# A change to a kernel

A Trainium2 kernel in Tile for eight cores. Each change is traced through the code before it is run; then its result is given, and at the end why.

## The inputs

From the reference program:

~~~python
kernel_name = 'mk_prb_d2_jaxref_r8_179cee'
~~~

The reference program's inputs, by name, type and shape, before any split over the cores:

~~~text
L0_attn_x: bfloat16 [4, 1024, 128]
L0_attn_w_kv_down: bfloat16 [128, 128]
L0_attn_w_kv_up: bfloat16 [128, 2048]
L0_attn_w_q: bfloat16 [128, 1024]
L0_attn_w_out: bfloat16 [1024, 128]
L0_ffn_w_gate: bfloat16 [352, 128]
L0_ffn_w_up: bfloat16 [352, 128]
L0_ffn_w_down: bfloat16 [128, 352]
L1_attn_wq: bfloat16 [128, 128]
L1_attn_bq: bfloat16 [128]
L1_attn_wk: bfloat16 [128, 128]
L1_attn_bk: bfloat16 [128]
L1_attn_wv: bfloat16 [128, 128]
L1_attn_bv: bfloat16 [128]
L1_attn_wo: bfloat16 [128, 128]
L1_attn_bo: bfloat16 [128]
L1_attn_rel_bias: bfloat16 [32, 16]
L1_ffn_W1: bfloat16 [512, 128]
L1_ffn_b1: bfloat16 [512]
L1_ffn_W2: bfloat16 [128, 512]
L1_ffn_b2: bfloat16 [128]
~~~

## The kernel

This version passes the check below. Parts that the changes do not touch are left out, as marked.

~~~python
import numpy as np
from concourse import bass, mybir
from concourse.libnrt import (
    PhysicalAddress,
    get_dma_mask_from_physical,
    logical_to_physical_core_id,
    TRN2_NUM_CORES_PER_NODE as NODE,
)
AF = mybir.ActivationFunctionType
ALU = mybir.AluOpType
AX = mybir.AxisListType
F32, F32R, F16, BF, U32, I32 = (mybir.dt.float32, mybir.dt.float32r, mybir.dt.float16, mybir.dt.bfloat16, mybir.dt.uint32, mybir.dt.int32)
GROUPS = [list(range(8))]
NEG = -1.0e30
S8 = float(np.sqrt(8.0))
EXPMASK = 0x7F800000
SHIFT = 25.0
RC_HI, RC_LO = 1e27, 1e-35
def input_shard_spec():
    b = ("core_a", "core_b")
    return {
        "L0_attn_x": (b, None, None),
        "L0_attn_w_q": (None, "hbm"),
        "L0_attn_w_out": ("hbm", None),
        "L0_ffn_w_gate": ("hbm", None),
        "L0_ffn_w_up": ("hbm", None),
        "L0_ffn_w_down": (None, "hbm"),
    }
def _phys(arm, rank):
    base = arm.logical - arm.logical % 8
    return logical_to_physical_core_id((base + rank) % NODE, arm.node_id_4, trn_type="TRN2")
def _route(arm, dst_rank):
    pd = _phys(arm, dst_rank)
    return dict(
        dma_engine_mask=get_dma_mask_from_physical(arm.pa.phys % NODE, pd),
        pid=PhysicalAddress.from_phys(pd).pnc,
        routing_id=arm.pa.rid,
    )
def _n_engines(arm, src, dst):
    return bin(get_dma_mask_from_physical(_phys(arm, src), _phys(arm, dst))).count("1")
def _buckets():
    r = np.arange(-127, 257)
    n = r
    nf = np.maximum(n, 1).astype(np.float32)
    large = 16 + (np.log(nf / np.float32(16)) / np.float32(np.log(8.0)) * np.float32(16)).astype(np.int32)
    large = np.minimum(large, 31)
    return np.maximum(np.where(n < 16, n, large), 0)
def kernel(tc, ins, outs):
    nc = tc.nc
    out = outs[0]
    mm = nc.tensor.matmul
    V, A, G = nc.vector, nc.scalar, nc.gpsimd
    import ml_dtypes
    eye = np.eye(128)
    kk, qq = np.meshgrid(np.arange(128), np.arange(128), indexing="ij")
# ... lines 56 to 96 left out
    with ExitStack() as es:
        cp = es.enter_context(tc.sbuf_pool(name="cp", bufs=1))
        wk2 = es.enter_context(tc.sbuf_pool(name="wk2", bufs=2))
        dr = es.enter_context(tc.tile_pool(name="dr", bufs=1, space=bass.MemoryType.DRAM))
        def T(shape, dt, name, tag=None):
            return cp.tile(shape, dt, name=name, tag=tag or name)
# ... lines 103 to 149 left out
        flip = T([128, 2, 128], F16, "flip")
# ... lines 151 to 188 left out
        def l1_zeros():
            for t in (twq, twk, qLt, kLt, qRt, kRt, *mpad):
                G.memset(t[:], 0.0)
            nc.sync.dma_start(out=qLt[0:5].rearrange("r a b c -> r (a b c)"), in_=c_qL[:, :])
            nc.sync.dma_start(out=kLt[0:5].rearrange("r a b c -> r (a b c)"), in_=c_kL[:, :])
            nc.sync.dma_start(out=qRt[0:5], in_=c_qR[bass.ds(h_s * 5, 5), :])
            nc.sync.dma_start(out=kRt[0:5], in_=c_kR[:, :])
        def l1_ones():
            G.memset(v1[:], 0.0)
            G.memset(v1[:, :, :, 8:9], 1.0)
        def ln_mv(src, n, nm):
            st = T([128, n, 6], F32, nm + "st")
            mv = T([128, n, 2], F32, nm + "mv")
            for t in range(n):
                V.bn_stats(out=st[:, t, :], in_=src(t))
                V.bn_aggr(out=mv[:, t, :], in_=st[:, t, :])
            return mv
        def ln_eps(mv, n, nm):
            v = T([128, n], F32, nm + "v")
            V.tensor_scalar(out=v[:], in0=mv[:, :, 1], scalar1=1e-5, scalar2=None, op0=ALU.add)
            return v
        def ln_rs(mv, n, nm):
            r = T([128, n], F32, nm + "r")
            G.tensor_tensor(out=r[:], in0=ln_eps(mv, n, nm)[:], in1=mhalf[:, 0:n], op=ALU.pow)
            return r
        def quant(x3, P, nb, out3, nm):
            bc = lambda ap: ap.unsqueeze(2).to_broadcast([P, nb, 16])
            sc = T([P, nb], F32, nm + "sc")
            y = wk2.tile([P, nb, 16], F32, tag="qy", name=nm + "y")
            def scale():
                am = T([P, nb], F32, nm + "am")
                V.tensor_reduce(out=am[:], in_=x3, axis=AX.X, op=ALU.max, apply_absolute_value=True)
                V.tensor_scalar(out=sc[:], in0=am[:], scalar1=float(np.float32(1.0 / 6.0)), scalar2=1e-12, op0=ALU.mult, op1=ALU.max)
                rc = T([P, nb], F32, nm + "rc")
                V.tensor_scalar(out=rc[:], in0=sc[:], scalar1=1.0 + 2.0**-22, scalar2=None, op0=ALU.mult)
                V.reciprocal(rc[:], rc[:])
                G.tensor_tensor(out=y[:], in0=x3, in1=bc(rc[:]), op=ALU.mult)
            def round_():
                K = wk2.tile([P, nb, 16], F32, tag="qK", name=nm + "K")
                V.tensor_scalar(out=K[:].bitcast(U32), in0=y[:].bitcast(U32), scalar1=EXPMASK, scalar2=None, op0=ALU.bitwise_and)
                V.tensor_scalar(out=K[:], in0=K[:], scalar1=1.0, scalar2=1.5 * 2.0**22, op0=ALU.max, op1=ALU.mult)
                V.tensor_tensor(out=y[:], in0=y[:], in1=K[:], op=ALU.add)
                V.tensor_tensor(out=y[:], in0=y[:], in1=K[:], op=ALU.subtract)
                G.tensor_tensor(out=out3, in0=y[:], in1=bc(sc[:]), op=ALU.mult)
            return scale, round_
        blk = lambda i: slice(128 * i, 128 * i + 128)
        def warm(o):
            n = o.shape[-1]
            mm(o, wt[:, 0:128], wt[:, 0:n], start=True, stop=True)
        with tc.collective(replica_groups=GROUPS, shared_outs=[rx[:], gat[:]], sems=6) as cc:
# ... lines 239 to 242 left out
            def big(name):
                return ps0.tile([128, 1024], F32, tag="st", bufs=3, name=name)
            def small(name, dt=F32, tag="m"):
                return ps0.tile([128, 512 if dt in (F32, F32R) else 1024], dt, tag=tag, bufs=1, name=name)
# ... lines 247 to 258 left out
            def norm0(ts, mv, r):
                for i, t in enumerate(ts):
                    last = V.tensor_scalar(out=xn16[:, t, :], in0=xb[:, t, :], scalar1=mv[:, i, 0:1], scalar2=r[:, i : i + 1], op0=ALU.subtract, op1=ALU.mult)
                return last
            def norm32(ts, mv, r):
                for i, t in enumerate(ts):
                    G.tensor_scalar(out=xn[:, t, :], in0=xb[:, t, :], scalar1=mv[:, i, 0:1], scalar2=r[:, i : i + 1], op0=ALU.subtract, op1=ALU.mult)
            def copy(eng, out, in_):
                (V.tensor_copy if eng is V else A.copy)(out=out, in_=in_)
            def front_t(t0, n):
                pt = small("pxT", F16)
                for i in range(n):
                    nc.tensor.transpose(pt[:, blk(i)], xn16[:, t0 + i, :], id16[:])
                A.copy(out=xnT[:, toks(t0, n)], in_=pt[:, 0 : 128 * n])
            def front_l(t0, n, eng, pre=0):
                p = small("plat", tag="m" if n == 4 else "po")
                for _ in range(pre):
                    warm(p[:, 0:512])
                mm(p[:, 0 : 128 * n], wkvd[:], xnT[:, toks(t0, n)], start=True, stop=True)
                copy(eng, latT[:, toks(t0, n)], p[:, 0 : 128 * n])
            def front_qk(dst, wsb, src, t0, n, c0, eng, scale=None):
                w = 128 if n == 1 else 512
                m = 512 // w if n == 1 else 2
                p = big("pqk")
                for d in range(m):
                    mm(p[:, w * d : w * d + 128 * n], wsb[:, blk(c0 + d)], src[:, toks(t0, n)], start=True, stop=True)
                o, i = dst[:, c0 : c0 + m, toks(t0, n)], p[:, 0 : w * m].rearrange("p (c n) -> p c n", c=m)[:, :, 0 : 128 * n]
                if scale:
                    A.mul(o, i, scale)
                else:
                    copy(eng, o, i)
            front_q = lambda t0, n, c0: front_qk(qT, wq0, xnT, t0, n, c0, A, 0.125)
            front_k = lambda t0, n, c0, eng: front_qk(kT, wkv[:, 0], latT, t0, n, c0, eng)
            def front_v(t, eng):
                p = big("pv")
                for d in range(2):
                    mm(p[:, half(d)], latT[:, blk(t + d)], wkv[:, 1, :], start=True, stop=True)
                copy(eng, v0[:, t : t + 2, :, 0:64], p[:].rearrange("p (t h d) -> p t h d", t=2, h=8))
            def rows(par):
                return slice(64 * par, 64 * par + 64)
            def normalise(j, po, k, hs):
                n = po.shape[1]
                V.reciprocal(rcs[:, j, k : k + n], po[:, :, 64])
                V.tensor_tensor(out=o16s[j][:].rearrange("p a b d -> p (a b) d")[:, hs, :], in0=po[:, :, 0:64], in1=rcs[:, j, k : k + n].unsqueeze(2).to_broadcast([128, n, 64]), op=ALU.mult)
            o16s = {}
            def true_banks(j, par):
                hs = [2 * c + par for c in range(4)]
                off = [(h, i) for h in hs for i in range(j)]
                return [[(h, j) for h in hs]] + [off[4 * b : 4 * b + 4] for b in range(len(off) // 4)]
            def true_max(j):
                mp = wk2.tile([128, 8, 8], F32, tag="mp", name="mp")
                for b in range(j + 1):
                    for par in range(2):
                        bl = true_banks(j, par)[b]
                        tl = big("s")
                        if b == 0:
                            mm(tl[:, 0:512], idbf, mskN.unsqueeze(1).to_broadcast([128, 4, 128]), start=True, stop=False)
                        for n, (h, i) in enumerate(bl):
                            mm(tl[:, blk(n)], qT[rows(par), h // 2, blk(j)], kT[rows(par), h // 2, blk(i)], start=(b > 0 and n == 0), stop=(n == 3))
                        t3 = tl[:, 0:512].rearrange("p (n k) -> p n k", n=4)
                        if b == 0:
                            V.tensor_reduce(out=mp[:, par::2, j], in_=t3, axis=AX.X, op=ALU.max)
                        else:
                            for n, (h, i) in enumerate(bl):
                                V.tensor_reduce(out=mp[:, h, i : i + 1], in_=tl[:, blk(n)], axis=AX.X, op=ALU.max)
                mg = mneg[j % 2]
                V.tensor_reduce(out=mg[:, 0:8], in_=mp[:, :, 0 : j + 1], axis=AX.X, op=ALU.max, negate=True)
                V.tensor_copy(mg[:, 64:72], mg[:, 0:8])
                return mg
            def true_scores(j, mt, par):
                pus = {}
                for b in range(j + 1):
                    bl = true_banks(j, par)[b]
                    tl = big("st")
                    if b == 0:
                        mm(tl[:, 0:512], idbf, mskT.unsqueeze(1).to_broadcast([128, 4, 128]), start=True, stop=False)
                    for n, (h, i) in enumerate(bl):
                        mm(tl[:, blk(n)], kT[rows(par), h // 2, blk(i)], qT[rows(par), h // 2, blk(j)], start=(b > 0 and n == 0), stop=False)
                    for n, (h, i) in enumerate(bl):
                        mm(tl[:, blk(n)], csel[rows(par), h, :], mt[rows(par), :], start=False, stop=(n == 3))
                    pu = wk2.tile([128, 512], BF, tag="put", name="put")
                    A.activation(pu[:], tl[:, 0:512], AF.Exp)
                    for n in range(4):
                        pus[bl[n]] = pu[:, blk(n)]
                return pus
            def true_values(j, par, pus, tag):
                if par == 0:
                    o16s[j] = wk2.tile([128, 2, 4, 64], F16, tag="o16", name="o16")
                po = big("po") if tag == "big" else small("po", tag=tag)
                po3 = po[:, 0:260].rearrange("p (h d) -> p h d", h=4)
                for c in range(4):
                    h = 2 * c + par
                    for i in range(j + 1):
                        mm(po3[:, c, :], pus[(h, i)], v0[:, i, h, :], start=(i == 0), stop=(i == j))
                normalise(j, po3, 4 * par, slice(par, 8, 2))
            def transpose_o(j, cs=range(4), tag="m"):
                p = small("poT", F16, tag=tag)
                for c in cs:
                    nc.tensor.transpose(p[:, blk(c)], o16s[j][:, c // 2, 2 * (c % 2) : 2 * (c % 2) + 2, :].rearrange("p a b -> p (a b)") , id16[:])
                sl = slice(128 * cs[0], 128 * cs[-1] + 128)
                V.tensor_copy(oT[:, j, sl], p[:, sl])
            mbig = T([128, 15, 128], BF, "mbig")
            def mask_table():
                G.memset(mbig[:, 0:7, :], 0.0)
                G.tensor_copy(mbig[:, 7, :], mskN)
                G.memset(mbig[:, 8:15, :], NEG)
            def true_pair(j, c):
                qf = wk2.tile([128, 128], F16, tag="qf", bufs=1, name="qf")
                V.tensor_copy(qf[:], qT[:, bass.ds(c, 1), bass.ds(128 * j, 128)].rearrange("p a b -> p (a b)"))
                kf = pp0.tile([128, 1024], F16, tag="pu", name="kf")
# ... lines 369 to 371 left out
                for par in range(2):
                    tl = big("stf")
                    for b in range(2):
                        mm(tl[:, half(b)], idbf, mbig[:, bass.ds(7 - j + 4 * b, 4), :].rearrange("p a b -> p (a b)"), start=True, stop=False)
                        mm(tl[:, half(b)], qf[rows(par), :], kf[rows(par), half(b)], start=False, stop=True)
                    nm = wk2.tile([128, 1], F32, tag="nmf", name="nmf")
                    V.tensor_reduce(out=nm[:], in_=tl[:], axis=AX.X, op=ALU.max, negate=True)
                    pu = pp0.tile([128, 1024], BF, tag="pu", name="puf")
                    A.activation(pu[:], tl[:], AF.Exp, bias=nm[:, 0:1])
                    pt = small("ptf", BF)
                    for i in range(8):
                        nc.tensor.transpose(pt[:, blk(i)], pu[:, blk(i)], idbf)
                    puT = pp0.tile([128, 1024], BF, tag="pu", name="putf")
                    V.tensor_copy(puT[:], pt[:])
                    for i in range(8):
                        mm(po3[:, par, :], puT[:, blk(i)], v0[:, i, bass.ds(2 * c + par, 1), :].rearrange("p a b -> p (a b)"), start=(i == 0), stop=(i == 7))
                rcf = wk2.tile([128, 2], F32, tag="rcf", name="rcf")
                V.reciprocal(rcf[:], po3[:, :, 64])
                of = wk2.tile([128, 2, 64], F16, tag="of", name="of")
# ... lines 391 to 394 left out
            def true_finish(j):
                pf = small("pff")
                for c in range(4):
                    mm(pf[:, 0:128], oT[:, bass.ds(j, 1), blk(c)].rearrange("p a b -> p (a b)"), wo0[:, c, :], start=(c == 0), stop=False)
                for a in range(2):
                    mm(pf[:, 0:128], hqT[:, a, bass.ds(128 * j, 128)], wdT[:, a, :], start=False, stop=(a == 1))
                V.tensor_copy(tx[:, bass.ds(j, 1), :].rearrange("p a b -> p (a b)"), pf[:, 0:128])
            pend = []
            pos = {}
            def unit(j, c):
                w = 128 * (j + 1)
                if j < 4:
                    t = big("st")
                    tl = [t[:, 512 * par : 512 * par + 512] for par in range(2)]
                else:
                    tl = [big("st")[:] for _ in range(2)]
                for _ in range(2 if j < 3 and j + c > 1 else j < 5):
                    warm(tl[0][:, 0:512])
                for i in range(j + 1):
                    for par in range(2):
                        mm(tl[par][:, blk(i)], kT[rows(par), c, blk(i)], qT[rows(par), c, blk(j)], start=(i % 4 == 0), stop=(i % 4 == 3 and i < j))
                for x in range(2):
                    for par in range(2):
                        mm(tl[par][:, blk(j)], cbf[rows(par), 3 * x, :], cbf[rows(par), 3 * x + 1, :], start=False, stop=(x == 1))
                pu = pp0.tile([128, 2, w], BF, tag="pu", name="pu")
                for par in range(2):
                    h = 2 * c + par
                    A.activation(pu[:, par, :], tl[par][:, 0:w], AF.Exp, bias=nb[:, h : h + 1])
                pend.append((j, c, pu))
            def drain(n=0):
                while len(pend) > n:
                    j, c, pu = pend.pop(0)
                    if c == 0:
                        o16s[j] = wk2.tile([128, 2, 4, 64], F16, tag="o16", name="o16")
                    if not pos:
                        pos[0] = small("ring", tag="po")
                    k = (4 * j + c) % 3
                    po3 = pos[0][:, 130 * k : 130 * k + 130].rearrange("p (h d) -> p h d", h=2)
                    for par in range(2):
                        h = 2 * c + par
                        for i in range(j + 1):
                            mm(po3[:, par, :], pu[:, par, blk(i)], v0[:, i, h, :], start=(i == 0), stop=(i == j))
                    normalise(j, po3, 2 * c, slice(2 * c, 2 * c + 2))
                    if c == 3:
                        late.append(j)
            late = []
            def attend(*todo):
                for j, c, *work in todo:
                    unit(j, c)
                    drain(1)
                    for w in work:
                        w()
                    if late and late[0] < j and c:
                        transpose_o(late.pop(0))
            def residual(sl):
                n = sl.stop - sl.start
                o = bass.ds(h_g * 4 + sl.start, n) if sl.start < 4 else bass.ds(sl.start - h_g * 4, n)
                G.tensor_tensor(out=xs[:, o, :], in0=xb[:, sl, :], in1=tx[:, sl, :], op=ALU.add)
            def finish_mm(pf, j, cs, ffn, first, last):
                todo = [(hqT[:, a, blk(j)], wdT[:, a, :]) for a in range(2) if ffn] + [(oT[:, j, blk(c)], wo0[:, c, :]) for c in cs]
                for n, (l, r) in enumerate(todo):
                    mm(pf, l, r, start=(first and n == 0), stop=(last and n == len(todo) - 1))
            def finish_out(pf, js):
                sl = slice(js[0], js[-1] + 1)
                V.tensor_copy(tx[:, sl, :], pf[:, 0 : 128 * len(js)].rearrange("p (a b) -> p a b", b=128))
                if js[-1] < 7:
                    residual(sl)
            def finish0(*js):
                pf = small("pf")
                for n, j in enumerate(js):
                    finish_mm(pf[:, blk(n)], j, range(4), True, True, True)
                finish_out(pf, js)
# ... lines 467 to 474 left out
            def ffn_wgt():
                p = small("pwg", F32R)
                for a in range(4):
                    nc.tensor.transpose(p[:, 88 * a : 88 * a + 88], wguq[:, a, :], id32r[0:88, 0:88])
                V.tensor_copy(wguT[:], p[:, 0:352])
            def ffn_wdt():
                p = small("pwd", F16)
                for a in range(2):
                    nc.tensor.transpose(p[0:88, blk(a)], wdq[:, 88 * a : 88 * a + 88], id16[:])
                V.tensor_copy(wdT[:], p[0:88, 0:256].rearrange("p (a b) -> p a b", a=2))
            hqT = T([88, 2, 1024], F16, "hqT")
            fx = {}
            def ffn_x(n):
                xq = fx["xq", n] = wk2.tile([128, 4, 128], F32R, tag="xq", bufs=1, name="xq")
                fx["qx", n] = quant(xn[:, 4 * n : 4 * n + 4, :].rearrange("p a (n s) -> p (a n) s", s=16), 128, 32, xq[:].rearrange("p a (n s) -> p (a n) s", s=16), f"qx{n}")
                fx["qx", n][0]()
            def ffn_xt(n):
                xqT = fx["xqT", n] = wk2.tile([128, 512], F32R, tag="xqT", bufs=1, name="xqT")
                p = small("pxq", F32R)
                for t in range(4):
                    nc.tensor.transpose(p[:, blk(t)], fx["xq", n][:, t, :], id32r[:])
                V.tensor_copy(xqT[:], p[:])
                fx["hid", n] = wk2.tile([128, 4, 176], F32, tag="hid", bufs=1, name="hid")
            def ffn_gu(n, t):
                xqT, hid = fx["xqT", n], fx["hid", n]
                p = big("pgu")
                p3 = p[:].rearrange("p (t n) -> p t n", t=2)
                for d in range(2):
                    mm(p3[:, d, 0:352], xqT[:, blk(t + d)], wguT[:], start=True, stop=True)
                th = wk2.tile([128, 2, 176], F32, tag="th", name="th")
                A.activation(th[:], p3[:, :, 0:176], AF.Tanh, scale=0.5)
                sg = wk2.tile([128, 2, 176], F32, tag="sg", name="sg")
                V.scalar_tensor_tensor(out=sg[:], in0=th[:], scalar=1.0, in1=p3[:, :, 0:176], op0=ALU.add, op1=ALU.mult)
                V.scalar_tensor_tensor(out=hid[:, t : t + 2, :], in0=sg[:], scalar=0.5, in1=p3[:, :, 176:352], op0=ALU.mult, op1=ALU.mult)
            def ffn_h(n):
                hq = fx["hq", n] = wk2.tile([128, 4, 176], F16, tag="hq", bufs=1, name="hq")
                fx["qh", n] = quant(fx["hid", n][:].rearrange("p a (n s) -> p (a n) s", s=16), 128, 44, hq[:].rearrange("p a (n s) -> p (a n) s", s=16), f"qh{n}")
                fx["qh", n][0]()
            def ffn_ht(n):
                p = small("phq", F16)
                for a in range(2):
                    for t in range(4):
                        nc.tensor.transpose(p[0:88, blk(4 * a + t)], fx["hq", n][:, t, 88 * a : 88 * a + 88], id16[:])
                V.tensor_copy(hqT[:, :, 512 * n : 512 * n + 512], p[0:88, :].rearrange("p (a n) -> p a n", a=2))
            wl1 = {}
            def l1_weights():
                p = small("pwl", BF)
                for n, nm in enumerate(("wq", "wk", "wv", "wo")):
                    nc.tensor.transpose(p[:, blk(n)], wl1raw[nm][:], idbf)
                p4 = lambda n: p[:, blk(n)].rearrange("p (g i d) -> p g i d", g=4, i=4)
                V.tensor_copy(twq[:, :, :, 0:8], p4(0))
                V.tensor_copy(twk[:, :, :, 0:8], p4(1))
                tvo = T([128, 2, 128], BF, "tvo")
                V.tensor_copy(tvo[:].rearrange("p a b -> p (a b)"), p[:, 256:512])
                wl1["wv"], wl1["wo"] = tvo[:, 0, :], tvo[:, 1, :]
            tab = T([128, 2, 16, 2, 128], F16, "tab")
            tabx = T([128, 2, 16, 128], F16, "tabx")
            def l1_tables():
# ... lines 533 to 536 left out
                vd = dr.tile([16, 384], F16, name="vd")
                nc.sync.dma_start(out=vd[:], in_=vec[:])
                with nc.allow_non_contiguous_dma(reason="Toeplitz"):
                    for b_, x0 in ((0, 0), (1, 128)):
                        src = bass.AP(tensor=vd[:].tensor, offset=vd[:].offset + x0, ap=[[1, 128], [384, 16], [1, 128]])
                        nc.sync.dma_start(out=tab[:, 0, :, b_, :], in_=src)
                    for a in range(2):
                        nc.sync.dma_start(out=tab[64 * a : 64 * a + 64, 1], in_=tab[64 - 64 * a : 128 - 64 * a, 0])
                    for r in range(4):
                        nc.sync.dma_start(
# ... lines 547 to 551 left out
            def l1_subdiag():
                for a in range(2):
                    V.tensor_scalar(out=tabx[:, a], in0=tab[:, a, :, 1, :], scalar1=hfl[:, 0:1], scalar2=None, op0=ALU.mult)
            def ternary(w, nm):
                a = T([128, 4, 128], BF, nm + "a")
                s1 = T([128, 1], F32, nm + "s1")
                def asum():
                    V.tensor_reduce(out=s1[:], in_=w[:].rearrange("p a b -> p (a b)"), axis=AX.X, op=ALU.add, apply_absolute_value=True)
                def codes():
                    p = small("pt" + nm)
                    mm(p[:, 0:1], ones32[:], s1[:], start=True, stop=True)
                    th = T([128, 2], F32, nm + "th")
                    V.tensor_scalar(out=th[:, 0:1], in0=p[:, 0:1], scalar1=1.0 / 65536.0, scalar2=1e-8, op0=ALU.mult, op1=ALU.max)
                    V.tensor_scalar(out=th[:, 0:1], in0=th[:, 0:1], scalar1=0.5, scalar2=None, op0=ALU.mult)
                    V.tensor_scalar(out=th[:, 1:2], in0=th[:, 0:1], scalar1=-1.0, scalar2=None, op0=ALU.mult)
                    V.tensor_scalar(out=a[:], in0=w[:], scalar1=th[:, 0:1], scalar2=None, op0=ALU.is_gt)
                    V.scalar_tensor_tensor(out=a[:], in0=w[:], scalar=th[:, 1:2], in1=a[:], op0=ALU.is_lt, op1=ALU.subtract)
                def turn():
                    p = alloc[0]("pu" + nm, BF)
                    for c in range(4):
                        nc.tensor.transpose(p[:, blk(c)], a[:, c, :], idbf)
                    wts[nm] = T([128, 4, 128], BF, nm + "t")
                    V.tensor_scalar(out=wts[nm][:].rearrange("p a b -> p (a b)"), in0=p[:, 0:512], scalar1=-1.0, scalar2=None, op0=ALU.mult)
                return asum, codes, turn
            alloc = [small]
            tern1, tern2 = ternary(wt1, "w1"), ternary(wt2, "w2")
# ... lines 578 to 582 left out
            def l1_consts():
                p = alloc[0]("pcr")
                mm(p[0:1, 0:128], bvc[:], wl1["wo"], start=True, stop=True)
                crow = wts["crow"] = T([1, 128], F32R, "crow")
                V.tensor_tensor(out=crow[:], in0=p[0:1, 0:128], in1=bob2[:, 0, :], op=ALU.add)
                V.tensor_tensor(out=crow[:], in0=crow[:], in1=bob2[:, 1, :], op=ALU.add)
            nb = T([128, 8], F32, "nb")
            run = lambda f, *a: (lambda: f(*a))
            def first_tile():
                pus = [true_scores(0, mt0, par) for par in range(2)]
                true_values(0, 0, pus[0], "big")
                true_values(0, 1, pus[1], "m")
                late.append(0)
            with tc.manual_schedule(engines={mybir.EngineType.PE, mybir.EngineType.Activation, mybir.EngineType.DVE, mybir.EngineType.Pool}):
                w = big("warm")
                expt = T([128, 1], F32, "expt")
                A.activation(expt[:], epst[:], AF.Exp)
                for n in range(14):
                    warm(w[:, 0:512])
                mvA = ln_mv(lambda t: xb[:, 0, :], 1, "lnA")
                rA = ln_rs(mvA, 1, "lnA")
                norm0([0], mvA, rA)
                front_t(0, 1)
                front_l(0, 1, A)
                mvB = ln_mv(lambda t: xb[:, 1 + t, :], 3, "lnB")
                rB = ln_rs(mvB, 3, "lnB")
                front_q(0, 1, 0)
# ... lines 610 to 622 left out
                mt0 = wk2.tile([128, 128], F16, tag="mt", name="mt")
                V.tensor_copy(mt0[:], p[:, 0:128])
                w = big("warm2")
                for _ in range(3):
                    warm(w[:, 0:512])
                p = small("pcb")
                mm(p[:, 0:8], ones32[0:8, :], dg[:], start=True, stop=True)
                V.tensor_scalar(out=nb[:], in0=p[:, 0:8], scalar1=SHIFT, scalar2=None, op0=ALU.add)
                mvC = ln_mv(lambda t: xb[:, 4 + t, :], 4, "lnC")
                rC = ln_rs(mvC, 4, "lnC")
                front_v(0, V)
# ... lines 634 to 636 left out
            with tc.issue_after(last.ins), tc.manual_schedule(engines={mybir.EngineType.PE, mybir.EngineType.Activation, mybir.EngineType.Pool}):
                attend(
# ... lines 639 to 648 left out
                    (3, 2, run(front_v, 6, V), q_wdn[1]),
                    (3, 3, l1_tables, lambda: fx["qx", 0][1]()),
                    (4, 0, l1_weights, run(ffn_x, 1)),
                    (4, 1, mask_table),
                    (4, 2, run(ffn_xt, 0), lambda: fx["qx", 1][1]()),
                    (4, 3, run(ffn_gu, 0, 0)),
                    (5, 0, run(ffn_gu, 0, 2), tern1[0]),
# ... lines 656 to 658 left out
                    (6, 0, run(ffn_gu, 1, 2), tern1[1]),
                    (6, 1, lambda: fx["qh", 0][1]()),
                    (6, 2, run(ffn_h, 1), tern1[2]),
                    (6, 3, run(ffn_ht, 0), tern2[0]),
                    (7, 0, run(finish0, 0, 1, 2, 3), lambda: fx["qh", 1][1]()),
                    (7, 1),
                    (7, 2, tern2[1]),
# ... lines 666 to 671 left out
                pf = big("pf")
                for n, j in enumerate((4, 5, 6)):
                    finish_mm(pf[:, blk(n)], j, range(4), True, True, True)
                pf7 = big("pf7")
                finish_mm(pf7[:, 0:128], 7, (0, 1), True, True, False)
                transpose_o(7, (2, 3))
                bad = T([128, 1], F32, "bad")
                V.tensor_scalar(out=bad[:], in0=ext[:, 0:1], scalar1=RC_HI, scalar2=None, op0=ALU.is_gt)
                V.scalar_tensor_tensor(out=bad[:], in0=ext[:, 1:2], scalar=RC_LO, in1=bad[:], op0=ALU.is_lt, op1=ALU.add)
                finish_out(pf, (4, 5, 6))
                p = big("pbad")
                mm(p[0:1, 0:1], bad[:], ones32[:, 0:1], start=True, stop=True)
                nbad = T([1, 1], I32, "nbad")
                V.tensor_copy(nbad[:], p[0:1, 0:1])
                finish_mm(pf7[:, 0:128], 7, (2, 3), False, False, True)
                finish_out(pf7, (7,))
            w1t = wts["w1"]
            rv = nc.values_load(nbad[0:1, 0:1], min_val=0, max_val=256)
            with tc.If(rv > 0):
                with tc.For_i(1, 8, 1) as j:
                    with tc.For_i(0, 4, 1) as c:
                        true_pair(j, c)
                    true_finish(j)
                residual(slice(0, 4))
                residual(slice(4, 7))
            for arm in tc.SwitchCoreId([mybir.EngineType.Pool], n=4 * NODE):
                d = 4 * ((arm.logical % 8) ^ 1) % 8
                for n in range(2):
                    o = d if n == 0 else 4 - d
                    cc.remote_dma(rx[:, 4 * n : 4 * n + 4, :], tx[:, o : o + 4, :], remote_sem=cc.sems[5 * n], **_route(arm, (arm.logical % 8) ^ 1))
            residual(slice(7, 8))
            for n in range(2):
                cc.wait_inc(cc.sems[5 * n], 16, acquire=[rx[:, 4 * n : 4 * n + 4, :]])
            l0.close()
            ps1 = es.enter_context(tc.psum_pool(name="ps1", bufs=1, reuse_waits="tile"))
            pp1 = es.enter_context(tc.sbuf_pool(name="pp1", bufs=11))
            def big1(name="d", dt=F32):
                return ps1.tile([128, 1024 if dt == F32 else 2048], dt, tag="d", bufs=3, name=name)
            def misc(name, dt=F32):
                return ps1.tile([128, 512 if dt == F32 else 1024], dt, tag="m", bufs=1, name=name)
            x1 = T([128, 8, 128], F32, "x1", "x32")
            x1p = T([128, 4, 128], F32, "x1p", "latT")
            xm16 = T([128, 8, 128], F16, "xm16", "x16")
            xmT = T([128, 1024], F16, "xmT", "xT")
            q1 = T([128, 2, 4, 512], F16, "q1", "qT")
            k1 = T([128, 4, 1024], F16, "k1", "kT")
            g1 = T([128, 4, 512], BF, "g1")
            qaug = {}
            def ln1_stats(n, ts):
                if n not in mv1:
                    mv1[n] = T([128, 4, 2], F32, f"ln1mv{n}")
                for t in ts:
                    st = T([128, 6], F32, f"ln1st{n}{t}")
                    V.bn_stats(out=st[:], in_=x1[:, 4 * n + t, :])
                    V.bn_aggr(out=mv1[n][:, t, :], in_=st[:])
            def ln1_sqrt(n):
                sd1[n] = T([128, 4], F32, f"sd{n}")
                A.activation(sd1[n][:], mv1[n][:, :, 1], AF.Sqrt, bias=epst[:, 0:1])
            def ln1_norm(n):
                r = T([128, 4], F32, f"rsd{n}")
                V.reciprocal(r[:], sd1[n][:])
                for i in range(4):
                    t = 4 * n + i
                    last = V.tensor_scalar(out=xm16[:, t, :], in0=x1[:, t, :], scalar1=mv1[n][:, i, 0:1], scalar2=r[:, i : i + 1], op0=ALU.subtract, op1=ALU.mult)
                return last
            mv1, sd1 = {}, {}
            def turn1(n):
                pt = misc("pxmT", F16)
                for i in range(4):
                    nc.tensor.transpose(pt[:, blk(i)], xm16[:, 4 * n + i, :], id16[:])
                for i in range(2):
                    A.copy(out=xmT[:, 512 * n + 256 * i : 512 * n + 256 * i + 256], in_=pt[:, 256 * i : 256 * i + 256])
            def const_q(g, p):
                mm(p[:, 0:512], qLt[:, g].rearrange("p a b -> p (a b)"), qRt[:], start=True, stop=False)
            def const_k(g, n, p):
                s = slice(512 * n, 512 * n + 512)
                mm(p[:, 0:512], kLt[:, g].rearrange("p a b -> p (a b)"), kRt[:, s], start=True, stop=False)
            def proj_q0(p):
                mm(p[:, 0:512], twq[:, 0].rearrange("p a b -> p (a b)"), xmT[:, 0:512], start=False, stop=True)
                split = [lambda v=v: A.activation(q1[:, v, 0, :], p[:, 0:512], AF.Copy, scale=vmask[:, v : v + 1]) for v in range(2)]
                split[0]()
                return split[1]
            def proj_q(g):
                p = misc("pq1")
                const_q(g, p)
                mm(p[:, 0:512], twq[:, g].rearrange("p a b -> p (a b)"), xmT[:, 0:512], start=False, stop=True)
                qf = wk2.tile([128, 512], F16, tag="qf1", name="qf1")
                A.mul(qf[:], p[:, 0:512], 1.0 / S8)
                for v in range(2):
                    for u in range(2):
                        r = rw(2 * u + v)
                        G.tensor_copy(q1[r, v, g, :], qf[r, :])
            def proj_k(g, n, where=None, ready=False):
                p = where or misc("pk1")
                s = slice(512 * n, 512 * n + 512)
                if not ready:
                    const_k(g, n, p)
                mm(p[:, 0:512], twk[:, g].rearrange("p a b -> p (a b)"), xmT[:, s], start=False, stop=True)
                A.copy(out=k1[:, g, s], in_=p[:, 0:512])
            def ffn1(c):
                p = ps1.tile([128, 512], F32, tag="o", bufs=1, name="ph1")
                mm(p[:], w1t[:, c, :], xmT[:, 0:512], start=True, stop=True)
                A.activation(g1[:, c, :], p[:], AF.Gelu, bias=b1f[:, c : c + 1])
            def values1(n):
                p = misc("pv1")
                for t in range(4):
                    mm(p[:, blk(t)], xmT[:, blk(4 * n + t)], wl1["wv"], start=(t == 0), stop=(t == 3))
                A.copy(out=v1[:, 4 * n : 4 * n + 4, :, 0:8], in_=p[:, 0:512].rearrange("p (t h d) -> p t h d", t=4, h=16))
            def rw(i):
                return slice(32 * i, 32 * i + 32)
            def rw2(u):
                return slice(64 * u, 64 * u + 64)
            def sub(t, r, x, h):
                return tab[r, x, h, 1, :] if t else tabx[r, x, h, :]
            steps = [(tp, g) for tp in range(2) for g in range(4)]
            dlist = [(s_, v, n, tt) for s_ in range(8) for v in range(2) for n in range(2) for tt in range(2)]
            alist = [(s_, kk, v) for s_ in range(8) for v in range(2) for kk in range(4)]
            mps, pts, po1, o16s1 = {}, {}, {}, {}
            def maxes(d, pre=0):
                s_, v, n, tt = d
                tp, g = steps[s_]
                t = 2 * tp + tt
                if (v, n, tt) == (0, 0, 0):
                    mps[s_] = wk2.tile([128, 2, 4, 2], F32, tag="mp1", name="mp1")
                tl = big1()
                bd = {t: "d", (t - 1) % 8: "s"}
                hit = [k for k in bd if k // 4 == n]
                def scores():
                    for _ in range(pre):
                        warm(tl[:, 0:512])
                    for u in range(2):
                        mm(tl[:, 512 * u : 512 * u + 512], q1[rw2(u), v, g, blk(t)], k1[rw2(u), g, 512 * n : 512 * n + 512], start=True, stop=(not hit))
                def band():
                    for m, k in enumerate(hit):
                        for x in range(2):
                            for u in range(2):
                                h = 4 * g + 2 * u + v
                                r = rw2(u)
                                tb = tab[r, x, h, 0, :] if bd[k] == "d" else sub(t, r, x, h)
                                c = 64 * (x == u)
                                o = 512 * u + 128 * (k % 4) + c
                                mm(tl[:, o : o + 64], tb, flip[r, x, c : c + 64], start=False, stop=(x == 1 and m == len(hit) - 1))
                    V.tensor_reduce(out=mps[s_][:, tt, v::2, n], in_=tl[:].rearrange("p (u k) -> p u k", u=2), axis=AX.X, op=ALU.max)
                return scores, band
            def augment_max(s_, v):
                V.tensor_reduce(out=mpad[s_ % 2][:, v, :, v::2, 8], in_=mps[s_][:, :, v::2, :], axis=AX.X, op=ALU.max, negate=True)
            def augment(s_, v):
                tp, g = steps[s_]
                p = misc("pma")
                mm(p[:, 0:256], id16[:], q1[:, v, g, 256 * tp : 256 * tp + 256], start=True, stop=False)
                for tt in range(2):
                    mm(p[:, blk(tt)], mpad[s_ % 2][:, v, tt].rearrange("p a b -> p (a b)"), id16[:], start=False, stop=(tt == 1))
                qa = qaug[s_, v] = wk2.tile([128, 256], F16, tag="qa", bufs=4, name="qa")
                copy(V if (s_, v) == (7, 1) else A, qa[:], p[:, 0:256])
            def exps(a, pre=0):
                s_, kk, v = a
                tp, g = steps[s_]
                t0 = 2 * tp
                qa = qaug[s_, v]
                tl = big1()
                todo = []
                for e in range(2):
                    k = 2 * kk + e
                    if k == t0:
                        todo.append((256 * e, 256 * e + 256, lambda r, x, h: tab[r, x, h].rearrange("p a b -> p (a b)")))
                    elif k == t0 + 1:
                        todo.append((256 * e + 128, 256 * e + 256, lambda r, x, h: tab[r, x, h, 0, :]))
                    elif k == (t0 - 1) % 8:
                        todo.append((256 * e, 256 * e + 128, lambda r, x, h: sub(t0, r, x, h)))
                def scores():
                    for _ in range(pre):
                        warm(tl[:, 0:512])
                    for e in range(2):
                        k = 2 * kk + e
                        for u in range(2):
                            mm(tl[:, 512 * u + 256 * e : 512 * u + 256 * e + 256], k1[rw2(u), g, blk(k)], qa[rw2(u), :], start=(e == 0), stop=(e == 1 and not todo))
                def band():
                    for n, (a0, a1, f) in enumerate(todo):
                        for x in range(2):
                            for u in range(2):
                                r = rw2(u)
                                mm(tl[:, 512 * u + a0 : 512 * u + a1], flip[r, x, :], f(r, x, 4 * g + 2 * u + v), start=False, stop=(x == 1 and n == len(todo) - 1))
                    pu = pp1.tile([128, 1024], BF, tag="pu1", name="pu1")
                    A.activation(pu[:], tl[:], AF.Exp)
                    for u in range(2):
                        for e in range(2):
                            pts[s_, 2 * u + v, 2 * kk + e] = pu[:, 512 * u + 256 * e : 512 * u + 256 * e + 256]
                return scores, band
            def values(s_, kk, heads=range(4)):
                g = steps[s_][1]
                if s_ % 2 == 0 and kk == 0 and s_ // 2 not in po1:
                    po1[s_ // 2] = ps1.tile([128, 512], F32, tag="o", bufs=1, name="po1")
                o = po1[s_ // 2][:, 256 * (s_ % 2) : 256 * (s_ % 2) + 256]
                for e in range(2):
                    k = 2 * kk + e
                    for i in heads:
                        mm(o[rw(i), :], v1[:, k, 4 * g + i, :], pts.pop((s_, i, k)), start=(k == 0), stop=(k == 7), tile_position=(0, 32 * i))
            oTs = {}
            def out_a(s_):
                o = po1[s_ // 2][:, 256 * (s_ % 2) : 256 * (s_ % 2) + 256]
                oTs[s_] = wk2.tile([128, 256], BF, tag="oTs", name="oTs")
                copy(V if s_ == 6 else A, oTs[s_][:], o)
            def out_b(s_):
                tp, g = steps[s_]
                if g == 0:
                    o16s1[tp] = wk2.tile([128, 2, 16, 8], F16, tag="o161", name="o161")
                p = misc("poT1", BF)
                for tt in range(2):
                    nc.tensor.transpose(p[:, blk(tt)], oTs[s_][:, tt::2], idbf)
                yield
                p4 = p[:, 0:256].rearrange("p (t i d) -> p t i d", t=2, i=4)
                rc = wk2.tile([128, 2, 4], F32, tag="rc1", name="rc1")
                V.reciprocal(rc[:], p4[:, :, :, 8])
                V.tensor_tensor(out=o16s1[tp][:, :, 4 * g : 4 * g + 4, :], in0=p4[:, :, :, 0:8], in1=rc[:].unsqueeze(3).to_broadcast([128, 2, 4, 8]), op=ALU.mult)
                yield
            ys = {}
            def fin1(tp, pf=None):
                o16 = o16s1.pop(tp)
# ... lines 890 to 892 left out
                oT1 = wk2.tile([128, 256], F16, tag="oT1", name="oT1")
                A.copy(out=oT1[:], in_=p[:, 0:256])
                yield
                if pf is None:
                    pf = misc("pf1")
                    fin_ffn(tp, pf)
                for tt in range(2):
                    mm(pf[:, blk(tt)], oT1[:, blk(tt)], wl1["wo"], start=False, stop=(tt == 1))
                yield
                ys[tp] = T([128, 256], BF, f"y{tp}")
                V.tensor_tensor(out=ys[tp][:], in0=pf[:, 0:256], in1=x1p[:, 2 * tp : 2 * tp + 2, :].rearrange("p a b -> p (a b)"), op=ALU.add)
                yield
            def fin_ffn(tp, pf, tts=range(2)):
                for tt in tts:
                    for c in range(4):
                        mm(pf[:, blk(tt)], g1[:, c, 256 * tp + tt : 256 * tp + 256 : 2], wts["w2"][:, c, :], start=(tt + c == 0), stop=False)
                    mm(pf[:, blk(tt)], ones32r[:], wts["crow"][:], start=False, stop=False)
            def send(tp, y):
                for arm in tc.SwitchCoreId([mybir.EngineType.Pool], n=4 * NODE):
                    rank = arm.logical % 8
                    cc.remote_dma(gat[:, rank, 2 * tp : 2 * tp + 2, :], y[:].rearrange("p (a b) -> p a b", a=2), remote_sem=cc.sems[1 + tp], **_route(arm, 0))
                    if rank == 0:
                        cc.wait_inc(cc.sems[1 + tp], sum(_n_engines(arm, r, 0) for r in range(8)), acquire=[gat[:]])
                for n in range(2):
                    (nc.sync, nc.scalar if tp else nc.sync)[n].dma_start(
                        out=out[:, :, :].rearrange("b (h t p n) c -> p (b h) t (n c)", h=2, p=128, n=2)[:, 4 * n : 4 * n + 4, tp, :],
                        in_=gat[:, 4 * n : 4 * n + 4, 2 * tp : 2 * tp + 2, :].rearrange("p r n c -> p r (n c)"),
                    )
            LEAD = 7
            with tc.manual_schedule(engines={mybir.EngineType.PE, mybir.EngineType.Activation}):
                expt1 = T([128, 1], F32, "expt1")
                A.activation(expt1[:], bad[:], AF.Sqrt)
                w = big1("warm")
                pq, pk = big1("pq1"), big1("pk1")
                for n in range(10):
                    warm(w[:, 0:512])
                const_q(0, pq)
                const_k(0, 0, pk)
                with tc.manual_schedule(engines={mybir.EngineType.DVE, mybir.EngineType.Pool}):
                    add = lambda E, a, b: E.tensor_tensor(out=x1[:, a:b, :], in0=xs[:, a:b, :], in1=rx[:, a:b, :], op=ALU.add)
                    add(V, 0, 2)
                    add(G, 2, 4)
                    add(G, 4, 6)
                    add(G, 6, 8)
                    ln1_stats(0, range(4))
                    ln1_sqrt(0)
                    ln1_stats(1, range(2))
                    ln1_norm(0)
                    ln1_stats(1, range(2, 4))
                    turn1(0)
                    ln1_sqrt(1)
                    last = ln1_norm(1)
                    for t in range(4):
                        for n in range(2):
                            r = 64 * (t % 2)
                            nc.sync.dma_start(out=x1p[r : r + 64, t - t % 2 + n, :], in_=x1[n::2, t, :])
                    G.memset(q1[:, :, 1:4, :], 0.0)
                with tc.issue_after(last.ins):
                    for _ in range(2):
                        warm(w[:, 0:512])
                    more_q = proj_q0(pq)
                    proj_k(0, 0, pk, True)
                    for _ in range(3):
                        warm(w[:, 0:512])
                    turn1(1)
                    more_q()
                    def after_max(d):
                        if d % 4 == 3:
                            augment_max(d // 8, (d // 4) % 2)
                    def gelu_table():
                        A.activation(expt1[:], sd1[1][:, 0:1], AF.Gelu)
# ... lines 964 to 969 left out
                    for d in range(LEAD):
                        sc, bn = maxes(dlist[d])
                        sc()
                        bn()
                        after_max(d)
                        if d == 5:
# ... lines 976 to 978 left out
                    slots = {n: [] for n in range(72)}
                    put = lambda n, f, *a: slots[n].append(lambda: f(*a))
                    alloc[0] = misc
                    put(3, values1, 0)
                    put(5, values1, 1)
                    put(17, tern2[2])
                    put(19, l1_consts)
                    for g, n0 in ((2, 1), (3, 9)):
                        put(n0, proj_q, g)
                        put(n0 + 4 - (g == 2), proj_k, g, 0)
                        put(n0 + 6, proj_k, g, 1)
                    for h in range(1, 16):
                        put(4 * h + 5 - LEAD - h // 15, augment, h // 2, h % 2)
                    for s_ in range(7):
                        for kk in range(4):
                            put(8 * s_ + 6 + (2 - s_ // 6) * kk, values, s_, kk)
                        put(8 * s_ + (12 if s_ < 6 else 10), out_a, s_)
                        ob = out_b(s_)
                        put(8 * s_ + (16 if s_ < 6 else 11), next, ob)
                        put(8 * s_ + (17 if s_ < 6 else 12), next, ob)
                    fin, pfs = [], []
                    put(60, lambda: pfs.append(big1("pf1")))
                    put(60, lambda: fin_ffn(1, pfs[0], (0,)))
                    put(61, lambda: fin_ffn(1, pfs[0], (1,)))
                    put(43, lambda: fin.append(fin1(0)))
                    for n in (43, 44, 45):
                        put(n, lambda: next(fin[0]))
                    for kk in range(4):
                        put(58 + kk, values, 7, kk, (0, 2))
                        put(62 + kk - kk // 3, values, 7, kk, (1, 3))
                    for n in range(len(slots)):
                        work = []
                        d = n + LEAD
                        if n < len(alist):
                            work.append(exps(alist[n], 1 if n > 58 else 0))
                        if d < len(dlist):
                            work.append(maxes(dlist[d]))
                        for sc, bn in work:
                            sc()
                            bn()
                        if d < len(dlist):
                            after_max(d)
                        for f in slots[n]:
                            f()
                    out_a(7)
                    for _ in out_b(7):
                        pass
                    for _ in fin1(1, pfs[0]):
                        pass
            for tp in range(2):
                send(tp, ys[tp])
~~~

## The check

Each version is built for the chip and then run in the instruction-level simulator with its race detector on. The run must end, and the outputs must be finite and agree with the reference within bounds. A version can fail by a data race, a semaphore race, a deadlock, NaN or inf, wrong values, a read of memory that it has not written, or a refusal by the build. The simulator fills memory that was never written with NaN and refuses most reads of bytes that still belong to an earlier tile. Tile gives a tile its slot at its first write; tiles of one tag take their slots in the order in which the code first writes them, while other ready work may be reordered; a deadlock over slots is found when the kernel is built.

## Change 1, to the kernel above

~~~diff
--- before.py
+++ after.py
@@ -704,9 +704,11 @@
                 cc.wait_inc(cc.sems[5 * n], 16, acquire=[rx[:, 4 * n : 4 * n + 4, :]])
             l0.close()
             ps1 = es.enter_context(tc.psum_pool(name="ps1", bufs=1, reuse_waits="tile"))
-            pp1 = es.enter_context(tc.sbuf_pool(name="pp1", bufs=11))
+            pp1 = es.enter_context(tc.sbuf_pool(name="pp1", bufs=22))
             def big1(name="d", dt=F32):
-                return ps1.tile([128, 1024 if dt == F32 else 2048], dt, tag="d", bufs=3, name=name)
+                return ps1.tile([128, 1024 if dt == F32 else 2048], dt, tag="d", bufs=2, name=name)
+            def one(name):
+                return ps1.tile([128, 512], F32, tag="e", bufs=2, name=name)
             def misc(name, dt=F32):
                 return ps1.tile([128, 512 if dt == F32 else 1024], dt, tag="m", bufs=1, name=name)
             x1 = T([128, 8, 128], F32, "x1", "x32")
@@ -828,35 +830,32 @@
                 tp, g = steps[s_]
                 t0 = 2 * tp
                 qa = qaug[s_, v]
-                tl = big1()
-                todo = []
-                for e in range(2):
-                    k = 2 * kk + e
+                def half(k):
+                    tl = one("e")
+                    todo = []
                     if k == t0:
-                        todo.append((256 * e, 256 * e + 256, lambda r, x, h: tab[r, x, h].rearrange("p a b -> p (a b)")))
+                        todo.append((0, 256, lambda r, x, h: tab[r, x, h].rearrange("p a b -> p (a b)")))
                     elif k == t0 + 1:
-                        todo.append((256 * e + 128, 256 * e + 256, lambda r, x, h: tab[r, x, h, 0, :]))
+                        todo.append((128, 256, lambda r, x, h: tab[r, x, h, 0, :]))
                     elif k == (t0 - 1) % 8:
-                        todo.append((256 * e, 256 * e + 128, lambda r, x, h: sub(t0, r, x, h)))
-                def scores():
-                    for _ in range(pre):
-                        warm(tl[:, 0:512])
-                    for e in range(2):
-                        k = 2 * kk + e
+                        todo.append((0, 128, lambda r, x, h: sub(t0, r, x, h)))
+                    def scores():
+                        for _ in range(pre):
+                            warm(tl[:, 0:512])
                         for u in range(2):
-                            mm(tl[:, 512 * u + 256 * e : 512 * u + 256 * e + 256], k1[rw2(u), g, blk(k)], qa[rw2(u), :], start=(e == 0), stop=(e == 1 and not todo))
-                def band():
-                    for n, (a0, a1, f) in enumerate(todo):
-                        for x in range(2):
-                            for u in range(2):
-                                r = rw2(u)
-                                mm(tl[:, 512 * u + a0 : 512 * u + a1], flip[r, x, :], f(r, x, 4 * g + 2 * u + v), start=False, stop=(x == 1 and n == len(todo) - 1))
-                    pu = pp1.tile([128, 1024], BF, tag="pu1", name="pu1")
-                    A.activation(pu[:], tl[:], AF.Exp)
-                    for u in range(2):
-                        for e in range(2):
-                            pts[s_, 2 * u + v, 2 * kk + e] = pu[:, 512 * u + 256 * e : 512 * u + 256 * e + 256]
-                return scores, band
+                            mm(tl[:, 256 * u : 256 * u + 256], k1[rw2(u), g, blk(k)], qa[rw2(u), :], start=(u == 0), stop=(u == 1 and not todo))
+                    def band():
+                        for n, (a0, a1, f) in enumerate(todo):
+                            for x in range(2):
+                                for u in range(2):
+                                    r = rw2(u)
+                                    mm(tl[:, 256 * u + a0 : 256 * u + a1], flip[r, x, :], f(r, x, 4 * g + 2 * u + v), start=False, stop=(x == 1 and u == 1 and n == len(todo) - 1))
+                        pu = pp1.tile([128, 512], BF, tag="pu1", name="pu1")
+                        A.activation(pu[:], tl[:], AF.Exp)
+                        for u in range(2):
+                            pts[s_, 2 * u + v, k] = pu[:, 256 * u : 256 * u + 256]
+                    return scores, band
+                return [lambda k=k: half(k) for k in (2 * kk, 2 * kk + 1)]
             def values(s_, kk, heads=range(4)):
                 g = steps[s_][1]
                 if s_ % 2 == 0 and kk == 0 and s_ // 2 not in po1:
@@ -923,7 +922,7 @@
                 expt1 = T([128, 1], F32, "expt1")
                 A.activation(expt1[:], bad[:], AF.Sqrt)
                 w = big1("warm")
-                pq, pk = big1("pq1"), big1("pk1")
+                pq, pk = one("pq1"), one("pk1")
                 for n in range(10):
                     warm(w[:, 0:512])
                 const_q(0, pq)
@@ -1010,10 +1009,11 @@
                         work = []
                         d = n + LEAD
                         if n < len(alist):
-                            work.append(exps(alist[n], 1 if n > 58 else 0))
+                            work.extend(exps(alist[n], 1 if n > 58 else 0))
                         if d < len(dlist):
-                            work.append(maxes(dlist[d]))
-                        for sc, bn in work:
+                            work.insert(1, lambda: maxes(dlist[d]))
+                        for f in work:
+                            sc, bn = f()
                             sc()
                             bn()
                         if d < len(dlist):
~~~

### Trace

1. The diff, hunk by hunk.
   - Pool `pp1`: `bufs=11` becomes 22. PSUM tag "d": 3 bufs become 2. A new helper `one` gives [128, 512] F32 tiles of tag "e", bufs 2.
   - `exps`: one [128, 1024] tile over two key blocks becomes two `half(k)` tiles of 512 columns. Head pair u moves from column 512*u to column 256*u. `pu` becomes [128, 512], and `pts` is filled per k. The function now returns two closures.
   - `pq, pk` move from `big1` to `one`.
   - The main loop extends `work` with closures, inserts the `maxes` closure at index 1, and calls each in turn.

2. PSUM space. Before, "d" held 3 × 4096 B = 6 banks, and "m" and "o" one each, which makes 8. After, "d" is 4 banks, "e" is 2 × 2048 B = 2, "m" 1 and "o" 1, again 8. `misc` with a 2-byte dtype is 1024 × 2 = 2048 B, so it stays one bank. The space fits exactly.

3. SBUF space of `pp1`. Before: 11 × 1024 × 2 B = 22528 B per partition. After: 22 × 512 × 2 B = 22528 B. There is no growth.

4. Can slots of "d" now run out in a cycle? `w = big1("warm")` takes one. Its printed uses end with the warm calls before `turn1(1)`. Each `maxes` tile is released by its own reduce in `band`, which depends on nothing later. `pf1` is taken at slot 60, where d = 67 is beyond `len(dlist)` = 64, so no `maxes` tile follows it, and the `exps` tiles no longer use this tag. No cycle appears in the printed lines.

5. Tag "e": `pq` and `pk` fill both slots. `pk` is read by `A.copy` in `proj_k`, and `pq` by `split[0]` and `more_q()`. All of these are issued before the main loop, so the first `one("e")` at n = 0 waits only on earlier reads. Both uses need 512 columns, namely `p[:, 0:512]`, which fits. A few lines around the LEAD loop are left out and are not guessed at.

6. Loop indices. At n = 0, `work` holds half(0) and half(1) of `alist[0]`, and the insert puts `maxes(dlist[7])` between them. The lambda reads `d` at once, within the same trip, so late binding does no harm. At n = 56, d = 63 is the last `maxes`. At n = 57 to 63 only the two halves remain. From n = 64 `work` is empty. `lambda k=k` binds k early. The inner name `half` hides the slice helper only inside `exps`, where that helper is not used.

7. Are the `pts` keys complete? For kk = 0..3, k runs 0..7, and each half writes u = 0, 1 under `2 * u + v`. `values` pops `(s_, i, k)` for i = 0..3, and both v are in `alist`. The first pop for s_ = 0, kk = 0 is at slot 6, while the v = 0 and v = 1 tiles for k = 0, 1 come at n = 0 and n = 4. Every key exists. At slot 6 seven trips have allocated 14 `pu1` tiles, under 22; with half-size tiles this is the earlier depth in bytes, so the slot waits are no tighter.

8. Do the written-bits still give the right sum? In `scores`, u = 0 has `start=True` over columns 0:256 and clears the whole bank's bits in all four quadrants. u = 1 has `start=False` over columns 256:512, finds the bits clear and overwrites. The two column ranges are disjoint, and the band matmuls then add. With tp = 0, t0 = 0: k = 0 adds 0:256, k = 1 adds 128:256 and k = 7 adds 0:128, matching the old offsets less 256*e. In issue order the arithmetic is right, and the one stop falls on the last matmul.

9. Which rows of the array do these matmuls use? The operands are `k1[rw2(u), g, blk(k)]` and `qa[rw2(u), :]`, and `rw2(u)` is `slice(64 * u, 64 * u + 64)`. So u = 0 contracts over partitions 0–63 and u = 1 over 64–127: two different row tiles of the array. The band matmuls alternate the same way with `flip[r, x, :]`.

10. Which bank does each write? In the old code u = 0 wrote columns 0:512 and u = 1 columns 512:1024 of a 4096 B tile, so each row tile had its own 2 KiB bank. In the new code `tl` is one bank: u = 0 writes bytes 0–1023 and u = 1 bytes 1024–2047, both over all 128 partitions. The two row tiles now share bank and quadrants.

11. Is anything between them an order? They are neighbouring instructions on TensorE, and no wait separates them: `qa` and `k1` are ready before the first. The Trainium skill's PSUM page states that different row tiles may not access one bank at the same time, that software must synchronise them, and that such writes raise a collision. The TensorE page adds that matmuls in different row groups run concurrently, a few ns apart. Completion in program order does not keep their writes apart. Tile inserts no wait between two TensorE instructions on a PSUM tile, and its bank guard leaves out exactly the case of row tiles sharing a bank.

12. Do other printed places put two row tiles into one bank? In `unit`, par gets separate 512-column banks or separate tiles. In `true_scores` and `true_max` one tile serves one par. In `maxes`, u selects column 512*u, a bank each. `values` uses column tiles, `tile_position=(0, 32*i)`, with full rows. `warm` and the `idbf` matmuls span all rows and so overlap any row group. Only the new `exps` mixes disjoint row tiles in a bank, from its first call (n = 0, k = 0) onward.

13. Weighing. Space, slots, keys, offsets and written-bits all hold, so neither a build refusal nor a deadlock is expected, and values in issue order would be right. The fault is the unordered pair of TensorE writes by row tiles 0–63 and 64–127 into one bank, in every half of every `exps`. The forecast is a PSUM bank conflict reported as a data race. The remaining doubt is whether the detector tracks row tiles within one engine.

Verdict before the run: it fails with a data race (chance of passing: 12 in 100).

### Result

The version failed with a data race.

~~~text
concourse.bass_interp.WorkerRaceCondition: Worker process crashed during simulation: 5 (exit code 1), 6 (exit code 1)
Worker 5 raised bass_rust.PsumBankConflict: PSUM bank conflict (core 4): PE WRITE(e_3064) and the earlier PE WRITE(e_3064) both use PSUM bank 5, partitions 0-31, and nothing orders them: the earlier instruction is PE instruction #2004 and engine PE is only synchronized with PE instructions through #1990. PSUM collision: two Tensor Engine matmuls from different row tiles (stationary operands at SBUF partitions 0 and 64, tiling mode 64x128) write the same PSUM bank quadrant (partitions 0-127 and 0-127) without ordering. The PE array runs different row tiles of one tiling mode concurrently; on tr [cut]
Prior Instruction I-3065 :  PE Matmult wait:S[Activation_88]>=99 out=[dt.float32@e_3064_set:[[512, 128], [1, 256]]] in=[dt.float16@qa_3054_set:[[256, 64], [1, 256]], dt.float16@k1_2859_set:[[4096, 64], [1, 128]]] start_tensor_calc=True stop_tensor_calc=False tile_size=(64, 128) tile_position=(0, 0) ldweights=False  layer=timed_kernel
Current Instruction I-3066 :  PE Matmult out=[dt.float32@e_3064_set+256:[[512, 128], [1, 256]]] in=[dt.float16@qa_3054_set+16384:[[256, 64], [1, 256]], dt.float16@k1_2859_set+262144:[[4096, 64], [1, 128]]] start_tensor_calc=False stop_tensor_calc=False tile_size=(64, 128) tile_position=(64, 0) ldweights=False  layer=timed_kernel
Prior Instruction Traceback:
File "kernel.py", line 1017, in kernel
sc()
File "kernel.py", line 846, in scores
mm(tl[:, 256 * u : 256 * u + 256], k1[rw2(u), g, blk(k)], qa[rw2(u), :], start=(u == 0), stop=(u == 1 and not todo))
~~~

## Trying a fix

Steps 9 to 11 found it: I-3065 (position (0, 0)) and I-3066 (position (64, 0), offset +256) are u = 0 and u = 1 of one `e_3064` in bank 5. A repair must give each row tile its own bank; splitting `exps` by u keeps the one-bank tiles.

~~~diff
--- before.py
+++ after.py
@@ -831,30 +831,31 @@
                 t0 = 2 * tp
                 qa = qaug[s_, v]
-                def half(k):
+                def half(u):
                     tl = one("e")
+                    r = rw2(u)
                     todo = []
-                    if k == t0:
-                        todo.append((0, 256, lambda r, x, h: tab[r, x, h].rearrange("p a b -> p (a b)")))
-                    elif k == t0 + 1:
-                        todo.append((128, 256, lambda r, x, h: tab[r, x, h, 0, :]))
-                    elif k == (t0 - 1) % 8:
-                        todo.append((0, 128, lambda r, x, h: sub(t0, r, x, h)))
+                    for e in range(2):
+                        k = 2 * kk + e
+                        if k == t0:
+                            todo.append((256 * e, 256 * e + 256, lambda r, x, h: tab[r, x, h].rearrange("p a b -> p (a b)")))
+                        elif k == t0 + 1:
+                            todo.append((256 * e + 128, 256 * e + 256, lambda r, x, h: tab[r, x, h, 0, :]))
+                        elif k == (t0 - 1) % 8:
+                            todo.append((256 * e, 256 * e + 128, lambda r, x, h: sub(t0, r, x, h)))
                     def scores():
                         for _ in range(pre):
                             warm(tl[:, 0:512])
-                        for u in range(2):
-                            mm(tl[:, 256 * u : 256 * u + 256], k1[rw2(u), g, blk(k)], qa[rw2(u), :], start=(u == 0), stop=(u == 1 and not todo))
+                        for e in range(2):
+                            mm(tl[:, 256 * e : 256 * e + 256], k1[r, g, blk(2 * kk + e)], qa[r, :], start=(e == 0), stop=(e == 1 and not todo))
                     def band():
                         for n, (a0, a1, f) in enumerate(todo):
                             for x in range(2):
-                                for u in range(2):
-                                    r = rw2(u)
-                                    mm(tl[:, 256 * u + a0 : 256 * u + a1], flip[r, x, :], f(r, x, 4 * g + 2 * u + v), start=False, stop=(x == 1 and u == 1 and n == len(todo) - 1))
+                                mm(tl[:, a0:a1], flip[r, x, :], f(r, x, 4 * g + 2 * u + v), start=False, stop=(x == 1 and n == len(todo) - 1))
                         pu = pp1.tile([128, 512], BF, tag="pu1", name="pu1")
                         A.activation(pu[:], tl[:], AF.Exp)
-                        for u in range(2):
-                            pts[s_, 2 * u + v, k] = pu[:, 256 * u : 256 * u + 256]
+                        for e in range(2):
+                            pts[s_, 2 * u + v, 2 * kk + e] = pu[:, 256 * e : 256 * e + 256]
                     return scores, band
-                return [lambda k=k: half(k) for k in (2 * kk, 2 * kk + 1)]
+                return [lambda u=u: half(u) for u in range(2)]
             def values(s_, kk, heads=range(4)):
                 g = steps[s_][1]
~~~

Every attention matmul of one `e` tile now uses the same 64 rows, and the other 64 rows write another bank. Sizes and counts stay: eight banks, two `pu1` tiles per trip, 22 slots. Each trip still fills both k for both u before `values` pops them. The remaining risk is a later fault that the early stop hid, likely around the two-slot tag `d` or a left-out line, or a slip in the band offsets; both look small. Chance of passing: 90 in 100.

The patched version passed the check.

The run confirms the cure: the conflict is gone, and neither tag `d` with two slots nor a left-out line hid a second fault; the patched version was not run on a chip. No wait is added. The "must" before the run was too strict: an ordering between the two row tiles' writes would also be a repair. One-bank `e` tiles and 22 `pu1` slots stay, as does the `maxes` work between the halves. Given up is the split by key block: each `Exp` now covers both key blocks of one u.

## Why change 1 failed

The rule is in the Trainium skill's PSUM page: matmuls from different row tiles may not write the same PSUM bank at the same time, and software must keep them apart. Disjoint columns do not help.

Before the change, `512 * u` put each row tile in its own bank of a 4096-byte tile.

A run on a chip would go wrong too: the page reports error 1004 for such writes at four or more fp32 columns per matmul, and these write 256.

The trace in hindsight. Steps 9 to 11 decided it, and they hold.

Step 5 left the lines around the LEAD loop open; the first run did not settle them, but the patched version passes with them unchanged. Step 13's doubt, whether the detector tracks row tiles inside one engine, is settled: it does.

To carry over. When a change repacks a PSUM tile, check for each bank which operand partitions its matmuls start from; two row tiles of one tiling mode with no ordering between them must not write the same bank in the same 32-partition quadrant, even for disjoint columns. Separate banks are the simple way to keep to this.
